# A change to a kernel

A Trainium2 kernel in Tile for eight cores. Each change is traced through the code before it is run; then its result is given, and at the end why.

## The inputs

From the reference program:

~~~python
kernel_name = 'mk_seq_postln_d1_jaxref_r8_a663a2'
~~~

The reference program's inputs, by name, type and shape, before any split over the cores:

~~~text
L0_attn_x: bfloat16 [1, 2048, 256]
L0_attn_Wq: bfloat16 [256, 256]
L0_attn_Wkv_down: bfloat16 [256, 64]
L0_attn_Wk_up: bfloat16 [64, 256]
L0_attn_Wv_up: bfloat16 [64, 256]
L0_ffn_gate_w: bfloat16 [16, 256]
L0_ffn_w1: bfloat16 [16, 176, 256]
L0_ffn_w2: bfloat16 [16, 256, 176]
L0_ffn_w3: bfloat16 [16, 176, 256]
L0_ffn_sw1: bfloat16 [352, 256]
L0_ffn_sw2: bfloat16 [256, 352]
L0_ffn_sw3: bfloat16 [352, 256]
~~~

## The kernel

This version passes the check below. Lines that stand in the diff are not repeated here, as marked.

~~~python
import numpy as np
import ml_dtypes
import concourse.bass as bass
import concourse.tile as tile
from concourse import mybir
BF = mybir.dt.bfloat16
F32 = mybir.dt.float32
FR = mybir.dt.float32r
U32 = mybir.dt.uint32
ACT = mybir.ActivationFunctionType
ALU = mybir.AluOpType
ALL = [list(range(8))]
AXES = ("core_a", "core_b", "hbm")
SHIFT = 80.0
def input_shard_spec():
    return {
        "L0_attn_Wq": (None, AXES),
        "L0_attn_Wk_up": (None, AXES),
        "L0_attn_Wv_up": (None, AXES),
        "L0_ffn_w1": (AXES, None, None),
        "L0_ffn_w2": (AXES, None, None),
        "L0_ffn_w3": (AXES, None, None),
        "L0_ffn_sw1": (AXES, None),
        "L0_ffn_sw2": (None, AXES),
        "L0_ffn_sw3": (AXES, None),
    }
def _rope_table():
    freqs = 1.0 / 10000.0 ** (np.arange(0, 12, 2, dtype=np.float32) / 12)
    emb = np.arange(2048, dtype=np.float32)[:, None] * freqs[None, :].astype(np.float32)
    c, s = np.cos(emb), np.sin(emb)
    t = np.zeros((2048, 32), np.float32)
    t[:, :4] = 1.0
    t[:, 4:16:2] = c
    t[:, 5:16:2] = c
    t[:, 18:24] = -s
# ... lines 36 to 73 stand in the diff
        nc.scalar.dma_start(out=wu[:, 0:32], in_=ins["L0_attn_Wk_up"][:, :])
        nc.scalar.dma_start(out=wu[:, 32:64], in_=ins["L0_attn_Wv_up"][:, :])
        wall = cp.tile([128, 2, 96], BF, name="wall")
# ... lines 77 to 109 stand in the diff
            nc.gpsimd.memset(t[:], 1.0)
            nc.gpsimd.affine_select(t[:], t[:], pattern=[[-1, 128]], compare_op=ALU.is_equal, fill=0.0, base=0, channel_multiplier=1)
        qk = cp.tile([128, 16, 4, 64], BF, name="qk")
        nc.gpsimd.memset(qk[:, :, :, 48:64], 0.0)
        nc.gpsimd.memset(qk[:, :, 0:2, 48:49], -SHIFT)
        nc.gpsimd.memset(qk[:, :, 2:4, 48:50], 1.0)
        va = cp.tile([128, 16, 98], FR, name="va")
        vz = cp.tile([128, 49], F32, name="vz")
        nc.gpsimd.memset(vz[:], 0.0)
        nc.gpsimd.memset(vz[:, 16:17], 1.0)
        for h in range(2):
            nc.gpsimd.tensor_copy(va[:, :, 49 * h + 16:49 * h + 49], vz[:, 16:49].unsqueeze(1).broadcast_to([128, 16, 33]))
        iota = cp.tile([128, 16], F32, name="iota")
        nc.gpsimd.iota(iota[:], pattern=[[1, 16]], base=0, channel_multiplier=0, allow_small_or_imprecise_dtypes=True)
        mhalf = cp.tile([128, 1], F32, name="mhalf")
# ... lines 125 to 163 stand in the diff
            tab = rope[:, js, :].unsqueeze(2)
# ... lines 165 to 248 stand in the diff
        w13 = cp.tile([128, 8, 2, 2, 396], BF, name="w13")
        w2T = cp.tile([128, 8, 3, 256], BF, name="w2T")
# ... lines 251 to 265 stand in the diff
                    nc.tensor.transpose(pw[:, c, 128 * h:128 * h + 128], w2n[:, h, 128 * c:128 * c + 128], idb[:])
# ... lines 267 to 272 stand in the diff
            nc.vector.tensor_copy(gT[:], pg[:])
            with tc.collective(replica_groups=ALL, shared_outs=[w13[:], w2T[:], w2L[:]], sems=1) as cc:
                (recv,) = cc.sems
                inc = cc.remote_dma_broadcast_einops(w13[:].rearrange("p r a h c -> p r (a h c)"), s13[:].rearrange("p a h c -> p (a h c)"), remote_sem=recv, repeat="R p f -> S p R f")
                inc += cc.remote_dma_broadcast_einops(w2T[:].rearrange("p r c d -> p r (c d)"), s2[:].rearrange("p c d -> p (c d)"), remote_sem=recv, repeat="R p f -> S p R f")
# ... lines 278 to 409 stand in the diff
~~~

## The check

Each version is built for the chip and then run in the instruction-level simulator with its race detector on. The run must end, and the outputs must be finite and agree with the reference within bounds. A version can fail by a data race, a semaphore race, a deadlock, NaN or inf, wrong values, a read of memory that it has not written, or a refusal by the build. The simulator fills memory that was never written with NaN and refuses most reads of bytes that still belong to an earlier tile. Tile gives a tile its slot at its first write; tiles of one tag take their slots in the order in which the code first writes them, while other ready work may be reordered; a deadlock over slots is found when the kernel is built.

## Change 1, to the kernel above

~~~diff
--- before.py
+++ after.py
@@ -36,38 +36,32 @@
     t[:, 26:32] = s
     return np.ascontiguousarray(t.reshape(16, 128, 32).transpose(1, 0, 2))
 def _selectors():
-    i = np.arange(384)
-    within = np.where(i < 176, 0, np.where(i < 352, 1, -1))
-    e = np.concatenate([np.where(within < 0, 16, 2 * r + within) for r in range(8)] + [np.full(96, 16)])
+    e = np.zeros((8, 3, 128), np.int64)
+    for r in range(8):
+        e[r, 0], e[r, 1] = 2 * r, 2 * r + 1
+        e[r, 2, 0:48], e[r, 2, 48:96], e[r, 2, 96:128] = 2 * r, 2 * r + 1, 16
+    e = e.reshape(-1)
     return (e[None, :] == np.arange(17)[:, None]).astype(ml_dtypes.bfloat16)
-def weave(main, side, every):
-    n = 0
-    alive = True
-    for _ in main:
-        n += 1
-        if alive and n % every == 0:
-            alive = next(side, "end") != "end"
-    for _ in side:
-        pass
 def kernel(tc, ins, outs):
     nc = tc.nc
     x = ins["L0_attn_x"]
-    out = outs[0]
-    pid = nc.sync.partition_id()
+    out = outs[0].rearrange("b s d -> (b s) d")
+    xf = x.rearrange("b s d -> (b s) d")
     rope_d = nc.inline_tensor(_rope_table(), name="ropetab")
     sel_d = nc.inline_tensor(_selectors(), name="seltab")
+    g_dram = nc.dram_tensor("g_dram", [2, 16, 128], BF)
     with (
         tc.sbuf_pool(name="const", bufs=1) as cp,
         tc.sbuf_pool(name="work", bufs=2) as wp,
-        tc.sbuf_pool(name="pbuf", bufs=6) as ppool,
+        tc.sbuf_pool(name="pbuf", bufs=8) as ppool,
         tc.psum_pool(name="ps_s", bufs=3) as ps_s,
         tc.psum_pool(name="ps_o", bufs=2) as ps_o,
         tc.psum_pool(name="ps_m", bufs=2) as ps_m,
         tc.psum_pool(name="ps_y", bufs=1) as ps_y,
+        tc.manual_schedule(engines={mybir.EngineType.PE, mybir.EngineType.Activation, mybir.EngineType.SP}),
     ):
-        x_sb = cp.tile([128, 16, 256], BF, name="x_sb")
-        xv = x.rearrange("b (t p) d -> p (b t) d", p=128)
-        nc.sync.dma_start(out=x_sb[:, 0:4, :], in_=xv[:, 0:4, :])
+        xT = cp.tile([128, 2, 2048], BF, name="xT")
+        nc.sync.dma_start_transpose(out=xT[:, :, 0:512], in_=xf[0:512, :])
         wd = cp.tile([128, 2, 64], BF, name="wd")
         nc.scalar.dma_start(out=wd[:], in_=ins["L0_attn_Wkv_down"].rearrange("(h p) l -> p h l", p=128))
         wu = cp.tile([64, 64], BF, name="wu")
@@ -77,33 +71,37 @@
         wlo = cp.tile([128, 2, 64], BF, name="wlo")
         nc.scalar.dma_start(out=wall[:, :, 0:32], in_=ins["L0_attn_Wq"].rearrange("(h p) c -> p h c", p=128))
         rope = cp.tile([128, 16, 32], F32, name="rope")
-        nc.sync.dma_start(out=rope[:], in_=rope_d[:, :, :])
-        for j in range(1, 4):
-            nc.sync.dma_start(out=x_sb[:, 4 * j:4 * j + 4, :], in_=xv[:, 4 * j:4 * j + 4, :])
+        nc.scalar.dma_start(out=rope[:, 0:4, :], in_=rope_d[:, 0:4, :])
+        nc.sync.dma_start_transpose(out=xT[:, :, 512:1024], in_=xf[512:1024, :])
+        nc.scalar.dma_start(out=rope[:, 4:16, :], in_=rope_d[:, 4:16, :])
+        for j in (2, 3):
+            nc.sync.dma_start_transpose(out=xT[:, :, 512 * j:512 * j + 512], in_=xf[512 * j:512 * j + 512, :])
         nat = {}
         for nm, snm in (("w1", "sw1"), ("w3", "sw3")):
             t = cp.tile([128, 3, 256], BF, name=nm + "n")
             tl = cp.tile([12, 256], BF, name=nm + "l")
-            flat = ins["L0_ffn_" + nm].rearrange("e i d -> (e i) d")
+            w = ins["L0_ffn_" + nm]
             sh = ins["L0_ffn_" + snm]
-            nc.sync.dma_start(out=t[:, 0:2, :], in_=flat[0:256, :].rearrange("(c p) d -> p c d", p=128))
-            nc.sync.dma_start(out=t[0:96, 2, :], in_=flat[256:352, :])
+            nc.sync.dma_start(out=t[:, 0:2, :], in_=w[:, 0:128, :].rearrange("e p d -> p e d"))
+            nc.sync.dma_start(out=t[0:48, 2, :], in_=w[0, 128:176, :])
+            nc.sync.dma_start(out=t[48:96, 2, :], in_=w[1, 128:176, :])
             nc.sync.dma_start(out=t[96:128, 2, :], in_=sh[0:32, :])
             nc.sync.dma_start(out=tl[:], in_=sh[32:44, :])
             nat[nm] = (t, tl)
         w2n = cp.tile([128, 2, 396], BF, name="w2n")
         for h in range(2):
-            nc.sync.dma_start(
-                out=w2n[:, h, 0:352].rearrange("p (e i) -> p e i", e=2),
-                in_=ins["L0_ffn_w2"][:, 128 * h:128 * h + 128, :].rearrange("e p i -> p e i"),
-            )
+            src = ins["L0_ffn_w2"][:, 128 * h:128 * h + 128, :].rearrange("e p i -> p e i")
+            nc.sync.dma_start(out=w2n[:, h, 0:256].rearrange("p (e i) -> p e i", e=2), in_=src[:, :, 0:128])
+            nc.sync.dma_start(out=w2n[:, h, 256:352].rearrange("p (e i) -> p e i", e=2), in_=src[:, :, 128:176])
         nc.sync.dma_start(out=w2n[:, :, 352:396], in_=ins["L0_ffn_sw2"].rearrange("(h p) i -> p h i", p=128))
         gw = cp.tile([16, 256], BF, name="gw")
         nc.sync.dma_start(out=gw[:], in_=ins["L0_ffn_gate_w"][:, :])
-        sel = cp.tile([128, 3168], BF, name="sel")
-        xo = cp.tile([128, 2, 256], BF, name="xo")
-        xov = x.rearrange("b (h r p) d -> (b r) p h d", h=2, r=8)
-        nc.sync.dma_start(out=xo[:], in_=xov[bass.ds(pid, 1)].rearrange("o p h d -> (o p) h d"))
+        pid = nc.sync.partition_id()
+        xo = [cp.tile([n, 256], BF, name=f"xo{i}") for i, n in enumerate((128, 64, 64))]
+        for t, (t0, n) in zip(xo, ((0, 128), (1024, 64), (1536, 64))):
+            v = xf[t0:t0 + 8 * n, :].rearrange("(r p) d -> r p d", r=8)
+            nc.sync.dma_start(out=t[:], in_=v[bass.ds(pid, 1)].rearrange("o p d -> (o p) d"))
+        sel = cp.tile([128, 3072], BF, name="sel")
         idb = cp.tile([128, 128], BF, name="idb")
         idf = cp.tile([128, 128], F32, name="idf")
         for t in (idb, idf):
@@ -125,39 +123,32 @@
         nc.gpsimd.memset(mhalf[:], -0.5)
         nc.gpsimd.memset(sel[:], 0.0)
         nc.sync.dma_start(out=sel[0:17, :], in_=sel_d[:, :])
-        gts = []
-        for hf in range(2):
-            gt = cp.tile([128, 128], BF, name=f"gt{hf}")
-            nc.gpsimd.memset(gt[:], 0.0)
-            gts.append(gt)
-        pd = ps_m.tile([64, 256], BF, name="pd", tag="m")
-        for h in range(2):
-            nc.tensor.transpose(pd[:, 128 * h:128 * h + 128], wd[:, h, :], idb[:])
-        wdT = cp.tile([64, 256], BF, name="wdT")
-        nc.vector.tensor_copy(wdT[:], pd[:])
-        pf = ps_m.tile([128, 2, 64], F32, name="pf", tag="m")
-        for h in range(2):
-            nc.tensor.matmul(pf[:, h, :], wdT[:, 128 * h:128 * h + 128], wu[:], start=True, stop=True)
-        nc.vector.tensor_copy(wall[:, :, 32:96], pf[:])
-        nc.vector.tensor_tensor(wlo[:], pf[:], wall[:, :, 32:96], ALU.subtract)
+        gt = cp.tile([128, 64], BF, name="gt")
+        nc.gpsimd.memset(gt[:], 0.0)
+        gb = [cp.tile([128, 8, 3, n], BF, name=f"gb{i}") for i, n in enumerate((128, 64, 64))]
+        for i in range(2):
+            nc.gpsimd.memset(gb[i][96:128, :, 2, :], 0.5)
+        def fold_weights():
+            pd = ps_m.tile([64, 256], BF, name="pd", tag="m")
+            for h in range(2):
+                nc.tensor.transpose(pd[:, 128 * h:128 * h + 128], wd[:, h, :], idb[:])
+            wdT = cp.tile([64, 256], BF, name="wdT")
+            nc.vector.tensor_copy(wdT[:], pd[:])
+            pf = ps_m.tile([128, 2, 64], F32, name="pf", tag="m")
+            for h in range(2):
+                nc.tensor.matmul(pf[:, h, :], wdT[:, 128 * h:128 * h + 128], wu[:], start=True, stop=True)
+            nc.vector.tensor_copy(wall[:, :, 32:96], pf[:])
+            nc.vector.tensor_tensor(wlo[:], pf[:], wall[:, :, 32:96], ALU.subtract)
         qT = cp.tile([128, 2048], BF, name="qT")
         kT = cp.tile([128, 2048], BF, name="kT")
-        def prep(j):
+        def qkv(j):
             js = slice(4 * j, 4 * j + 4)
-            xT = wp.tile([128, 2, 512], BF, name="xT")
-            pt = ps_m.tile([128, 2, 512], BF, name="pt", tag="m")
-            for i in range(4):
-                for h in range(2):
-                    nc.tensor.transpose(pt[:, h, 128 * i:128 * i + 128], x_sb[:, 4 * j + i, 128 * h:128 * h + 128], idb[:])
-            nc.vector.tensor_copy(xT[:], pt[:])
-            yield
             pq = ps_m.tile([128, 4, 96], F32, name="pq", tag="m")
             for i in range(4):
                 for h in range(2):
-                    xt = xT[:, h, 128 * i:128 * i + 128]
+                    xt = xT[:, h, 512 * j + 128 * i:512 * j + 128 * i + 128]
                     nc.tensor.matmul(pq[:, i, :], xt, wall[:, h, :], start=h == 0, stop=False)
                     nc.tensor.matmul(pq[:, i, 32:96], xt, wlo[:, h, :], start=False, stop=h == 1)
-            nc.scalar.copy(va[:, js, :].rearrange("p t (h c) -> p t h c", h=2)[:, :, :, 0:16], pq[:, :, 64:96].rearrange("p t (h c) -> p t h c", h=2))
             src = pq[:, :, 0:64].rearrange("p t (h c) -> p t h c", h=4)
             a = wp.tile([128, 4, 4, 16], F32, name="ra")
             b = wp.tile([128, 4, 4, 16], F32, name="rb")
@@ -165,84 +156,87 @@
             nc.vector.tensor_tensor(a[:], src, tab[:, :, :, 0:16].broadcast_to([128, 4, 4, 16]), ALU.mult)
             nc.vector.tensor_tensor(b[:, :, :, 0::2], src[:, :, :, 1::2], tab[:, :, :, 16:24].broadcast_to([128, 4, 4, 8]), ALU.mult)
             nc.vector.tensor_tensor(b[:, :, :, 1::2], src[:, :, :, 0::2], tab[:, :, :, 24:32].broadcast_to([128, 4, 4, 8]), ALU.mult)
+            nc.scalar.copy(va[:, js, :].rearrange("p t (h c) -> p t h c", h=2)[:, :, :, 0:16], pq[:, :, 64:96].rearrange("p t (h c) -> p t h c", h=2))
             nc.vector.tensor_tensor(a[:], a[:], b[:], ALU.add)
             nc.vector.tensor_copy(qk[:, js, :, 0:16], a[:])
             nc.vector.tensor_tensor(qk[:, js, 0:2, 16:32], a[:, :, 0:2, :], qk[:, js, 0:2, 0:16], ALU.subtract)
             nc.vector.tensor_tensor(qk[:, js, 2:4, 32:48], a[:, :, 2:4, :], qk[:, js, 2:4, 0:16], ALU.subtract)
             nc.vector.tensor_copy(qk[:, js, 0:2, 32:48], qk[:, js, 0:2, 0:16])
             nc.vector.tensor_copy(qk[:, js, 2:4, 16:32], qk[:, js, 2:4, 0:16])
-            yield
+        def qk_turn(j):
             pr = ps_m.tile([128, 2, 512], BF, name="pr", tag="m")
-            for s in range(2):
+            for s in (1, 0):
                 for i in range(4):
                     nc.tensor.transpose(pr[:, s, 128 * i:128 * i + 128], qk[:, 4 * j + i, 2 * s:2 * s + 2].rearrange("p h c -> p (h c)"), idb[:])
+            nc.vector.tensor_copy(kT[:, 512 * j:512 * j + 512], pr[:, 1, :])
             nc.vector.tensor_copy(qT[:, 512 * j:512 * j + 512], pr[:, 0, :])
-            nc.vector.tensor_copy(kT[:, 512 * j:512 * j + 512], pr[:, 1, :])
-            yield
-        o_send = [cp.tile([128, 8, 34], F32, name=f"o_send{h}") for h in range(2)]
-        o_recv = [cp.tile([128, 8, 34], F32, name=f"o_recv{h}") for h in range(2)]
-        def attend(j):
-            po = [ps_o.tile([49, 512], F32, name="po", tag="o") for _ in range(2)]
-            groups = [[(kb, 0, 512, 0)] for kb in range(4 * j + 1)]
-            groups.append([(4 * j + 1, 0, 384, 128), (4 * j + 3, 384, 128, 384)])
-            groups.append([(4 * j + 2, 0, 256, 256)])
-            count = [0, 0]
-            total = 2 * (4 * j + 4)
-            def scores(g):
+        o_send = [cp.tile([n, 8, 34], F32, name=f"o_send{i}") for i, n in enumerate((128, 64, 64))]
+        o_recv = [cp.tile([n, 8, 34], F32, name=f"o_recv{i}") for i, n in enumerate((128, 64, 64))]
+        class Block:
+            def __init__(self, j):
+                self.j = j
+                self.groups = [[(4 * j + 1, 0, 384, 128), (4 * j + 3, 384, 128, 384)], [(4 * j + 2, 0, 256, 256)]]
+                self.groups += [[(kb, 0, 512, 0)] for kb in range(4 * j, -1, -1)]
+                self.count = [0, 0]
+                self.total = 2 * (4 * j + 4)
+                self.po = None
+            def scores(self, g):
+                j = self.j
                 width = sum(s[2] for s in g)
-                ps = []
-                for h in range(2):
-                    s_ps = ps_s.tile([128, 512], F32, name="s_ps", tag="s")
-                    for kb, off, w, qo in g:
+                s_ps = [ps_s.tile([128, 512], F32, name="s_ps", tag="s") for _ in range(2)]
+                for kb, off, w, qo in g:
+                    for h in range(2):
                         nc.tensor.matmul(
-                            s_ps[:, off:off + w],
+                            s_ps[h][:, off:off + w],
                             kT[64 * h:64 * h + 50, 128 * kb:128 * kb + 128],
                             qT[64 * h:64 * h + 50, 512 * j + qo:512 * j + 512],
                             start=True, stop=True, tile_position=(64 * h, 0),
                         )
+                ps = []
+                for h in range(2):
                     p_sb = ppool.tile([128, 512], FR, name="p_sb", tag="p")
-                    nc.scalar.activation(p_sb[:, 0:width], s_ps[:, 0:width], ACT.Exp, scale=0.25)
+                    nc.scalar.activation(p_sb[:, 0:width], s_ps[h][:, 0:width], ACT.Exp, scale=0.25)
                     for kb, off, w, qo in g:
                         if kb >= 4 * j:
                             seg = p_sb[:, off:off + 128]
                             nc.gpsimd.affine_select(seg, seg, pattern=[[1, 128]], compare_op=ALU.is_ge, fill=0.0, base=0, channel_multiplier=-1)
                     ps.append(p_sb)
                 return ps
-            def values(g, ps):
+            def values(self, g, ps):
+                if self.po is None:
+                    self.po = [ps_o.tile([49, 512], F32, name="po", tag="o") for _ in range(2)]
                 for kb, off, w, qo in g:
                     for h in range(2):
                         for z in range(2):
                             nc.tensor.matmul(
-                                po[z][:, qo:512],
+                                self.po[z][:, qo:512],
                                 va[64 * z:64 * z + 64, kb, 17 * h:17 * h + 49],
                                 ps[h][64 * z:64 * z + 64, off:off + w],
-                                start=count[z] == 0, stop=count[z] == total - 1,
+                                start=self.count[z] == 0, stop=self.count[z] == self.total - 1,
                                 tile_position=(64 * z, 0), skip_group_check=True,
                             )
-                            count[z] += 1
-            prev = None
-            for g in groups:
-                ps = scores(g)
-                if prev is not None:
-                    values(*prev)
-                prev = (g, ps)
-                yield
-            values(*prev)
-            o_sb = wp.tile([49, 512], F32, name="o_sb")
-            nc.scalar.copy(o_sb[:], po[0][:])
-            nc.vector.tensor_tensor(o_sb[:], o_sb[:], po[1][:], ALU.add)
-            ot = ps_m.tile([128, 4, 64], F32, name="ot", tag="m")
-            for i in range(4):
-                nc.tensor.transpose(ot[:, i, 0:49], o_sb[:, 128 * i:128 * i + 128], idf[0:49, 0:49])
-            dst = o_send[j // 2][:, 4 * (j % 2):4 * (j % 2) + 4, :].rearrange("p s (h c) -> p s h c", h=2)
-            nc.vector.tensor_copy(dst[:, :, 0, :], ot[:, :, 0:17])
-            nc.vector.tensor_copy(dst[:, :, 1, :], ot[:, :, 32:49])
-            yield
-        def exchange(hf):
-            with tc.collective(replica_groups=ALL, shared_outs=[o_recv[hf][:]], sems=1) as cc:
+                            self.count[z] += 1
+            def evacuate(self):
+                self.oa = wp.tile([49, 512], F32, name="oa")
+                ob = wp.tile([49, 512], F32, name="ob")
+                nc.scalar.copy(self.oa[:], self.po[0][:])
+                nc.vector.tensor_copy(ob[:], self.po[1][:])
+                nc.vector.tensor_tensor(self.oa[:], self.oa[:], ob[:], ALU.add)
+            def turn(self):
+                j = self.j
+                n = 128 if j < 2 else 64
+                m = 512 // n
+                ot = ps_m.tile([n, m, 64], F32, name="ot", tag="m")
+                for i in range(m):
+                    nc.tensor.transpose(ot[:, i, 0:49], self.oa[:, n * i:n * i + n], idf[0:49, 0:49])
+                dst = o_send[max(j - 1, 0)][:, (4 * j if j < 2 else 0):(4 * j + 4 if j < 2 else 8), :].rearrange("p s (h c) -> p s h c", h=2)
+                src = ot[:].rearrange("p s (h c) -> p s h c", h=2)[:, :, :, 0:17]
+                nc.vector.tensor_copy(dst, src)
+        def exchange(i):
+            with tc.collective(replica_groups=ALL, shared_outs=[o_recv[i][:]], sems=1) as cc:
                 (recv,) = cc.sems
-                inc = cc.remote_dma_broadcast_einops(o_recv[hf][:], o_send[hf][:], remote_sem=recv, rearrange="R p S f -> S p R f")
-                cc.wait_inc(recv, inc, acquire=[o_recv[hf][:]])
+                inc = cc.remote_dma_broadcast_einops(o_recv[i][:], o_send[i][:], remote_sem=recv, rearrange="R p S f -> S p R f")
+                cc.wait_inc(recv, inc, acquire=[o_recv[i][:]])
         s13 = cp.tile([128, 2, 2, 396], BF, name="s13")
         s2 = cp.tile([128, 3, 256], BF, name="s2")
         s2l = cp.tile([12, 256], BF, name="s2l")
@@ -251,15 +245,15 @@
         w2L = cp.tile([96, 256], BF, name="w2L")
         gT = cp.tile([128, 2, 16], BF, name="gT")
         w13L = cp.tile([128, 2, 2, 8, 12], BF, name="w13L")
-        def prep_weights():
-            for k, nm in enumerate(("w1", "w3")):
-                t, tl = nat[nm]
-                pw = ps_m.tile([128, 2, 512], BF, name="pw", tag="m")
-                for h in range(2):
-                    for c in range(3):
-                        nc.tensor.transpose(pw[:, h, 128 * c:128 * c + 128], t[:, c, 128 * h:128 * h + 128], idb[:])
-                    nc.tensor.transpose(pw[:, h, 384:396], tl[:, 128 * h:128 * h + 128], idb[0:12, 0:12])
-                nc.vector.tensor_copy(s13[:, k], pw[:, :, 0:396])
+        def turn_w13(k):
+            t, tl = nat[("w1", "w3")[k]]
+            pw = ps_m.tile([128, 2, 512], BF, name="pw", tag="m")
+            for h in range(2):
+                for c in range(3):
+                    nc.tensor.transpose(pw[:, h, 128 * c:128 * c + 128], t[:, c, 128 * h:128 * h + 128], idb[:])
+                nc.tensor.transpose(pw[:, h, 384:396], tl[:, 128 * h:128 * h + 128], idb[0:12, 0:12])
+            nc.vector.tensor_copy(s13[:, k], pw[:, :, 0:396])
+        def turn_w2():
             pw = ps_m.tile([128, 4, 256], BF, name="pw2", tag="m")
             for h in range(2):
                 for c in range(3):
@@ -267,6 +261,7 @@
                 nc.tensor.transpose(pw[0:12, 3, 128 * h:128 * h + 128], w2n[:, h, 384:396], idb[:])
             nc.vector.tensor_copy(s2[:], pw[:, 0:3, :])
             nc.vector.tensor_copy(s2l[:], pw[0:12, 3, :])
+        def gather_weights():
             pg = ps_m.tile([128, 2, 16], BF, name="pg", tag="m")
             for h in range(2):
                 nc.tensor.transpose(pg[:, h, :], gw[:, 128 * h:128 * h + 128], idb[0:16, 0:16])
@@ -278,132 +273,246 @@
                 inc += cc.remote_dma_broadcast_einops(w2L[:], s2l[:], remote_sem=recv, repeat="R p f -> S (R p) f")
                 cc.wait_inc(recv, inc, acquire=[w13[:], w2T[:], w2L[:]])
             nc.gpsimd.tensor_copy(w13L[:], w13[:, :, :, :, 384:396].rearrange("p r k h c -> p k h r c"))
-        fin_s = [cp.tile([128, 256], BF, name=f"fin_s{h}") for h in range(2)]
-        fin_r = [cp.tile([128, 8, 256], BF, name=f"fin_r{h}") for h in range(2)]
-        def layernorm(dst, src):
+        def layernorm(dst, src, n):
             st = wp.tile([128, 6], F32, name="st")
-            nc.vector.bn_stats(st[:], src)
+            nc.vector.bn_stats(st[0:n], src)
             mv = wp.tile([128, 2], F32, name="mv")
-            nc.vector.bn_aggr(mv[:], st[:])
+            nc.vector.bn_aggr(mv[0:n], st[0:n])
             ve = wp.tile([128, 1], F32, name="ve")
-            nc.vector.tensor_scalar(ve[:], mv[:, 1:2], 1e-5, None, ALU.add)
+            nc.vector.tensor_scalar(ve[0:n], mv[0:n, 1:2], 1e-5, None, ALU.add)
             rs = wp.tile([128, 1], F32, name="rs")
-            nc.gpsimd.tensor_tensor(rs[:], ve[:], mhalf[:], ALU.pow)
-            nc.vector.tensor_scalar(dst, src, mv[:, 0:1], rs[:], ALU.subtract, ALU.mult)
-        def w13c(k, r, c, h):
-            return w13[:, r, k, h, 128 * c:128 * c + 128] if r < 8 else w13L[:, k, h].rearrange("p r c -> p (r c)")
-        chunks = [(r, c) for r in range(8) for c in range(3)] + [(8, 0)]
-        def moe(hf, silu):
-            half = 1.0 if silu else 0.5
-            o = o_recv[hf][:].rearrange("p r (h c) -> p r h c", h=2)
-            rl = wp.tile([128, 8, 2, 1], F32, name="rl")
-            nc.vector.reciprocal(rl[:], o[:, :, :, 16:17])
-            xr = wp.tile([128, 256], F32, name="xr")
-            nc.vector.tensor_tensor(xr[:].rearrange("p (r h c) -> p r h c", r=8, h=2), o[:, :, :, 0:16], rl[:].broadcast_to([128, 8, 2, 16]), ALU.mult)
-            nc.vector.tensor_tensor(xr[:], xr[:], xo[:, hf, :], ALU.add)
-            x1 = wp.tile([128, 256], F32, name="x1")
-            layernorm(x1[:], xr[:])
-            yield
-            px = ps_m.tile([128, 2, 128], F32, name="px", tag="m")
-            for h in range(2):
-                nc.tensor.transpose(px[:, h, :], x1[:, 128 * h:128 * h + 128], idf[:])
-            xh = wp.tile([128, 2, 128], BF, name="xh")
-            xl = wp.tile([128, 2, 128], BF, name="xl")
-            nc.vector.tensor_copy(xh[:], px[:])
-            nc.vector.tensor_tensor(xl[:], px[:], xh[:], ALU.subtract)
-            pl = ps_m.tile([128, 16], F32, name="pl", tag="m")
-            n = 0
-            for t in (xh, xl):
+            nc.gpsimd.tensor_tensor(rs[0:n], ve[0:n], mhalf[0:n], ALU.pow)
+            nc.vector.tensor_scalar(dst, src, mv[0:n, 0:1], rs[0:n], ALU.subtract, ALU.mult)
+        def w13c(k, c, h):
+            return w13[:, c // 3, k, h, 128 * (c % 3):128 * (c % 3) + 128] if c < 24 else w13L[:, k, h].rearrange("p r c -> p (r c)")
+        class Piece:
+            def __init__(self, i, tail):
+                self.i, self.n, self.tail = i, (128, 64, 64)[i], tail
+                n = self.n
+                self.base = (0, 1024, 1536)[i]
+                self.x1 = cp.tile([n, 256], F32, name=f"x1_{i}")
+                self.xh = cp.tile([128, 2, n], BF, name=f"xh_{i}")
+                self.hT = cp.tile([128, 25, n], BF, name=f"hT_{i}")
+                self.fs = cp.tile([n, 256], BF, name=f"fs_{i}")
+                self.fr = cp.tile([n, 8, 256], BF, name=f"fr_{i}")
+                per = 256 // n
+                self.batches = [list(range(c, c + per)) for c in range(0, 24, per)] + [[24]]
+                self.y = None
+            def norm(self):
+                n, i = self.n, self.i
+                o = o_recv[i][:].rearrange("p r (h c) -> p r h c", h=2)
+                rl = wp.tile([n, 8, 2, 1], F32, name=f"rl{i}")
+                nc.vector.reciprocal(rl[:], o[:, :, :, 16:17])
+                xr = wp.tile([n, 256], F32, name=f"xr{i}")
+                nc.vector.tensor_tensor(xr[:].rearrange("p (r h c) -> p r h c", r=8, h=2), o[:, :, :, 0:16], rl[:].broadcast_to([n, 8, 2, 16]), ALU.mult)
+                nc.vector.tensor_tensor(xr[:], xr[:], xo[i][:], ALU.add)
+                layernorm(self.x1[:], xr[:], n)
+            def turn(self):
+                n = self.n
+                px = ps_m.tile([128, 2, 128], F32, name="px", tag="m")
                 for h in range(2):
-                    nc.tensor.matmul(pl[:], t[:, h, :], gT[:, h, :], start=n == 0, stop=n == 3)
-                    n += 1
-            lg = wp.tile([128, 16], F32, name="lg")
-            nc.vector.tensor_copy(lg[:], pl[:])
-            m8 = wp.tile([128, 8], F32, name="m8")
-            i8 = wp.tile([128, 8], U32, name="i8")
-            nc.vector.max(m8[:], lg[:])
-            nc.vector.max_index(i8[:], m8[:], lg[:])
-            nm = wp.tile([128, 1], F32, name="nm")
-            nc.vector.tensor_scalar(nm[:], m8[:, 0:1], -1.0, None, ALU.mult)
-            eg = wp.tile([128, 16], F32, name="eg")
-            se = wp.tile([128, 1], F32, name="se")
-            nc.scalar.activation(eg[:], lg[:], ACT.Exp, bias=nm[:], accum_out=se[:])
-            fi = wp.tile([128, 2], F32, name="fi")
-            nc.vector.tensor_copy(fi[:], i8[:, 0:2])
-            mk = wp.tile([128, 16], F32, name="mk")
-            nc.vector.tensor_scalar(mk[:], iota[:], fi[:, 0:1], None, ALU.is_equal)
-            nc.vector.scalar_tensor_tensor(mk[:], iota[:], fi[:, 1:2], mk[:], ALU.is_equal, ALU.add)
-            re = wp.tile([128, 1], F32, name="re")
-            nc.vector.reciprocal(re[:], se[:])
-            nc.vector.tensor_scalar(mk[:], mk[:], re[:], half, ALU.mult, ALU.mult)
-            g = wp.tile([128, 17], BF, name="g")
-            nc.vector.memset(g[:, 16:17], half)
-            nc.vector.tensor_tensor(g[:, 0:16], eg[:], mk[:], ALU.mult)
-            pgt = ps_m.tile([17, 128], BF, name="pgt", tag="m")
-            nc.tensor.transpose(pgt[:], g[:], idb[:])
-            gt = gts[hf]
-            nc.vector.tensor_copy(gt[0:17, :], pgt[:])
-            yield
-            y = ps_y.tile([128, 256], F32, name="y", tag="y")
-            hT = wp.tile([128, 25, 128], BF, name="hT")
-            step = 4 if silu else 2
-            for c0 in range(0, 25, step):
-                cs = list(range(c0, min(c0 + step, 25)))
+                    nc.tensor.transpose(px[:, h, 0:n], self.x1[:, 128 * h:128 * h + 128], idf[0:n, 0:n])
+                self.xl = wp.tile([128, 2, n], BF, name=f"xl{self.i}")
+                nc.vector.tensor_copy(self.xh[:], px[:, :, 0:n])
+                nc.vector.tensor_tensor(self.xl[:], px[:, :, 0:n], self.xh[:], ALU.subtract)
+            def gate(self):
+                n, i = self.n, self.i
+                pl = ps_m.tile([n, 16], F32, name="pl", tag="m")
+                k = 0
+                for t in (self.xh, self.xl):
+                    for h in range(2):
+                        nc.tensor.matmul(pl[:], t[:, h, :], gT[:, h, :], start=k == 0, stop=k == 3)
+                        k += 1
+                lg = wp.tile([n, 16], F32, name=f"lg{i}")
+                nc.vector.tensor_copy(lg[:], pl[:])
+                m8 = wp.tile([n, 8], F32, name=f"m8{i}")
+                i8 = wp.tile([n, 8], U32, name=f"i8{i}")
+                nc.vector.max(m8[:], lg[:])
+                nm = wp.tile([n, 1], F32, name=f"nm{i}")
+                nc.vector.tensor_scalar(nm[:], m8[:, 0:1], -1.0, None, ALU.mult)
+                nc.vector.max_index(i8[:], m8[:], lg[:])
+                self.eg = wp.tile([n, 16], F32, name=f"eg{i}")
+                self.se = wp.tile([n, 1], F32, name=f"se{i}")
+                fi = wp.tile([n, 2], F32, name=f"fi{i}")
+                nc.vector.tensor_copy(fi[:], i8[:, 0:2])
+                self.mk = wp.tile([n, 16], F32, name=f"mk{i}")
+                nc.vector.tensor_scalar(self.mk[:], iota[0:n], fi[:, 0:1], None, ALU.is_equal)
+                nc.vector.scalar_tensor_tensor(self.mk[:], iota[0:n], fi[:, 1:2], self.mk[:], ALU.is_equal, ALU.add)
+                self.lg, self.nm = lg, nm
+            def gate_exp(self):
+                n, i = self.n, self.i
+                nc.scalar.activation(self.eg[:], self.lg[:], ACT.Exp, bias=self.nm[:], accum_out=self.se[:])
+                re = wp.tile([n, 1], F32, name=f"re{i}")
+                nc.vector.reciprocal(re[:], self.se[:])
+                nc.vector.tensor_scalar(self.mk[:], self.mk[:], re[:], 0.5, ALU.mult, ALU.mult)
+                self.g = wp.tile([n, 17], BF, name=f"g{i}")
+                nc.vector.memset(self.g[:, 16:17], 0.5)
+                nc.vector.tensor_tensor(self.g[:, 0:16], self.eg[:], self.mk[:], ALU.mult)
+            def gate_turn(self):
+                n, i = self.n, self.i
+                pgt = ps_m.tile([17, n], BF, name="pgt", tag="m")
+                nc.tensor.transpose(pgt[:], self.g[:], idb[0:n, 0:n])
+                nc.vector.tensor_copy(gt[0:17, :], pgt[:]) if self.tail else self.spread(pgt)
+            def spread(self, pgt):
+                n, i = self.n, self.i
+                gs = wp.tile([16, n], BF, name=f"gs{i}")
+                nc.vector.tensor_copy(gs[:], pgt[0:16, :])
+                gd = g_dram[i][:, 0:n]
+                nc.sync.dma_start(out=gd, in_=gs[:])
+                gv = gd.rearrange("(r w) t -> r w t", w=2)
+                for w in range(2):
+                    nc.sync.dma_start(out=gb[i][:, :, w, :], in_=gv[:, w, :].unsqueeze(0).broadcast_to([128, 8, n]))
+                for w in range(2):
+                    nc.sync.dma_start(out=gb[i][48 * w:48 * w + 48, :, 2, :], in_=gv[:, w, :].unsqueeze(0).broadcast_to([48, 8, n]))
+            def spread_pe(self, b):
+                n, i = self.n, self.i
+                pg = ps_m.tile([128, 8, n], F32, name="pgb", tag="m")
+                for c in range(8):
+                    nc.tensor.matmul(pg[:, c, :], sel[:, 128 * (8 * b + c):128 * (8 * b + c) + 128], gt[:], start=True, stop=True)
+                nc.scalar.copy(gb[i][:].rearrange("p r w t -> p (r w) t")[:, 8 * b:8 * b + 8, :], pg[:])
+            def up(self, b):
+                n, i = self.n, self.i
+                cs = self.batches[b]
+                m = 96 if cs[0] == 24 else 128
                 nn = len(cs)
-                if silu:
-                    h1 = ps_s.tile([128, 4, 128], F32, name="h1", tag="s")
-                    h3 = ps_o.tile([128, 4, 128], F32, name="h3", tag="o")
-                    h1, h3 = h1[:, 0:nn], h3[:, 0:nn]
+                per = 256 // n
+                if self.tail and b % 5 >= 2:
+                    u = ps_s.tile([128, 2, per, n], F32, name="u", tag="s")
                 else:
-                    u = ps_m.tile([128, 2, 2, 128], F32, name="u", tag="m")
-                    h1, h3 = u[:, 0, 0:nn], u[:, 1, 0:nn]
-                for k, dst in ((0, h1), (1, h3)):
+                    u = ps_m.tile([128, 2, per, n], F32, name="u", tag="m")
+                for k in range(2):
                     for c in cs:
-                        m = 96 if c == 24 else 128
                         for h in range(2):
-                            nc.tensor.matmul(dst[0:m, c - c0, :], w13c(k, *chunks[c], h), xh[:, h, :], start=h == 0, stop=h == 1)
-                pgb = ps_m.tile([128, 4, 128], F32, name="pgb", tag="m")
-                for c in cs:
-                    m = 96 if c == 24 else 128
-                    nc.tensor.matmul(pgb[0:m, c - c0, :], sel[:, 128 * c:128 * c + m], gt[:], start=True, stop=True)
-                m = 96 if c0 == 24 else 128
-                uu = wp.tile([128, 4, 128], BF, name="uu", tag="uu")
-                if silu:
-                    nc.scalar.activation(uu[0:m, 0:nn], h1[0:m], ACT.Silu)
+                            nc.tensor.matmul(u[0:m, k, c - cs[0], :], w13c(k, c, h), self.xh[:, h, :], start=h == 0, stop=h == 1)
+                h1, h3 = u[0:m, 0, 0:nn], u[0:m, 1, 0:nn]
+                hT = self.hT[0:m, cs[0]:cs[0] + nn, :]
+                th = wp.tile([128, per, n], BF, name=f"th{i}", bufs=3)[0:m, 0:nn]
+                uu = wp.tile([128, per, n], BF, name=f"uu{i}", bufs=3)[0:m, 0:nn]
+                nc.scalar.activation(th, h1, ACT.Tanh, scale=0.5)
+                nc.vector.scalar_tensor_tensor(uu, th, 1.0, h1, ALU.add, ALU.mult)
+                if m == 96:
+                    nc.vector.scalar_tensor_tensor(hT, uu, 0.5, h3, ALU.mult, ALU.mult)
                 else:
-                    th = wp.tile([128, 2, 128], BF, name="th", tag="th")
-                    nc.scalar.activation(th[0:m, 0:nn], h1[0:m], ACT.Tanh, scale=0.5)
-                    nc.vector.scalar_tensor_tensor(uu[0:m, 0:nn], th[0:m, 0:nn], 1.0, h1[0:m], ALU.add, ALU.mult)
-                nc.vector.tensor_tensor(uu[0:m, 0:nn], uu[0:m, 0:nn], h3[0:m], ALU.mult)
-                nc.vector.tensor_tensor(hT[0:m, c0:c0 + nn, :], uu[0:m, 0:nn], pgb[0:m, 0:nn], ALU.mult)
-                for c in cs:
-                    r, cc = chunks[c]
-                    if r < 8:
-                        nc.tensor.matmul(y[:], hT[:, c, :], w2T[:, r, cc, :], start=c == 0, stop=False)
+                    nc.vector.tensor_tensor(uu, uu, h3, ALU.mult)
+                    g = gb[i][:].rearrange("p r w t -> p (r w) t")[:, cs[0]:cs[0] + nn, :]
+                    nc.vector.tensor_tensor(hT, uu, g, ALU.mult)
+            def down(self, b):
+                n, i = self.n, self.i
+                if self.y is None:
+                    shape = [128, 256] if n == 128 else [128, 2, n]
+                    self.y = ps_o.tile(shape, F32, name="y", tag="o") if self.tail else ps_y.tile(shape, F32, name="y", tag="y")
+                for c in self.batches[b]:
+                    hT = self.hT[:, c, :] if c < 24 else self.hT[0:96, c, :]
+                    w2 = w2T[:, c // 3, c % 3, :] if c < 24 else w2L[:]
+                    if n == 128:
+                        nc.tensor.matmul(self.y[:], hT, w2, start=c == 0, stop=c == 24)
                     else:
-                        nc.tensor.matmul(y[:], hT[0:96, c, :], w2L[:], start=False, stop=True)
-                yield
-            x2 = wp.tile([128, 256], F32, name="x2")
-            nc.vector.tensor_tensor(x2[:], x1[:], y[:], ALU.add)
-            layernorm(fin_s[hf][:], x2[:])
-            yield
-        def finish(hf):
-            with tc.collective(replica_groups=ALL, shared_outs=[fin_r[hf][:]], sems=1) as cc:
-                (recv,) = cc.sems
-                inc = cc.remote_dma_broadcast_einops(fin_r[hf][:], fin_s[hf][:], remote_sem=recv, repeat="R p f -> S p R f")
-                cc.wait_inc(recv, inc, acquire=[fin_r[hf][:]])
-            nc.sync.dma_start(out=out.rearrange("b (h r p) d -> h p (b r) d", h=2, r=8)[hf], in_=fin_r[hf][:])
-        def run(g):
-            for _ in g:
-                pass
-        run(prep(0))
-        weave(attend(0), prep(1), 1)
-        prep_weights()
-        weave(attend(1), prep(2), 2)
-        exchange(0)
-        weave(attend(2), prep(3), 2)
-        weave(attend(3), moe(0, False), 1)
-        exchange(1)
-        finish(0)
-        run(moe(1, True))
-        finish(1)
+                        for h in range(2):
+                            nc.tensor.matmul(self.y[:, h, :], w2[:, 128 * h:128 * h + 128], hT, start=c == 0 and h == 0, stop=c == 24 and h == 1, skip_group_check=True)
+            def close(self):
+                n, i = self.n, self.i
+                y = self.y
+                if n == 64:
+                    ys = wp.tile([128, 2, n], F32, name=f"ys{i}")
+                    nc.scalar.copy(ys[:], y[:])
+                    y = ps_m.tile([n, 256], F32, name="yt", tag="m")
+                    for h in range(2):
+                        nc.tensor.transpose(y[:, 128 * h:128 * h + 128], ys[:, h, :], idf[:])
+                x2 = wp.tile([n, 256], F32, name=f"x2{i}")
+                nc.vector.tensor_tensor(x2[:], self.x1[:], y[:], ALU.add)
+                layernorm(self.fs[:], x2[:], n)
+            def publish(self):
+                n, i = self.n, self.i
+                with tc.collective(replica_groups=ALL, shared_outs=[self.fr[:]], sems=1) as cc:
+                    (recv,) = cc.sems
+                    inc = cc.remote_dma_broadcast_einops(self.fr[:], self.fs[:], remote_sem=recv, repeat="R p f -> S p R f")
+                    cc.wait_inc(recv, inc, acquire=[self.fr[:]])
+                nc.sync.dma_start(out=out[self.base:self.base + 8 * n, :].rearrange("(r p) d -> p r d", r=8), in_=self.fr[:])
+        P = [Piece(0, False), Piece(1, False), Piece(2, True)]
+        blocks = [Block(j) for j in range(4)]
+        steps = [(bl, g) for bl in blocks for g in bl.groups]
+        last = {}
+        for n, (bl, g) in enumerate(steps):
+            last[bl.j] = n
+        side = []
+        def add(step, fn, *a):
+            side.append((step, fn, a))
+        def add_piece(p, step):
+            add(step, p.turn)
+            add(step + 1, p.gate)
+            add(step + 3, p.gate_exp)
+            add(step + 4, p.gate_turn)
+            nb = len(p.batches)
+            for b in range(nb + 1):
+                if b < nb:
+                    add(step + 4, p.up, b)
+                if b:
+                    add(step + 4, p.down, b - 1)
+            add(step + 4, p.close)
+            add(step + 4, p.publish)
+        add(0, turn_w13, 0)
+        add(0, qk_turn, 1)
+        add(1, turn_w13, 1)
+        add(2, qkv, 2)
+        add(3, turn_w2)
+        add(4, gather_weights)
+        add(5, qk_turn, 2)
+        add(8, qkv, 3)
+        add(last[1] + 2, lambda: (blocks[1].turn(), exchange(0), P[0].norm()))
+        add(last[1] + 3, qk_turn, 3)
+        add_piece(P[0], last[1] + 8)
+        side1 = list(side)
+        side.clear()
+        add(last[2] + 2, lambda: (blocks[2].turn(), exchange(1), P[1].norm()))
+        add_piece(P[1], last[2] + 9)
+        side2 = list(side)
+        queues = [side1, side2]
+        def pop(step, k):
+            for _ in range(k):
+                for q in queues:
+                    if q and q[0][0] <= step:
+                        _, fn, a = q.pop(0)
+                        fn(*a)
+                        break
+        fold_weights()
+        qkv(0)
+        qkv(1)
+        qk_turn(0)
+        LOOK = 2
+        ready = {}
+        for n in range(LOOK):
+            ready[n] = steps[n][0].scores(steps[n][1])
+        for n, (bl, g) in enumerate(steps):
+            if n + LOOK < len(steps):
+                pop(n, 1)
+                ready[n + LOOK] = steps[n + LOOK][0].scores(steps[n + LOOK][1])
+            pop(n, 1 if n > last[1] else 0)
+            bl.values(g, ready.pop(n))
+            if n == last[bl.j]:
+                bl.evacuate()
+                if bl.j == 0:
+                    side1.insert(0, (n + 2, bl.turn, ()))
+        pop(10 ** 6, 2)
+        blocks[3].turn()
+        exchange(2)
+        P[2].norm()
+        while any(queues):
+            pop(10 ** 6, 1)
+        p = P[2]
+        p.turn()
+        p.gate()
+        p.up(0)
+        p.gate_exp()
+        p.up(1)
+        p.up(2)
+        p.gate_turn()
+        p.up(3)
+        for b in range(3):
+            p.spread_pe(b)
+        for b in range(4, 7):
+            p.up(b)
+            p.down(b - 4)
+        for b in range(3, 7):
+            p.down(b)
+        p.close()
+        p.publish()
~~~

### Trace

**Step 1. The diff, hunk by hunk.**
- `_selectors`: 24 chunks of 128 columns replace the old packing. `weave` is gone.
- Setup: `g_dram` is new, `pbuf` grows to 8, `tc.manual_schedule` covers PE, Activation and SP, and `xT` is filled by DMA transposes instead of PE.
- - Loads: `w1`, `w3` and `w2` are split per expert at 128 and 48 rows (columns for `w2`). `xo` becomes three tiles, and `sel` shrinks to 3072 columns.
- `gt` becomes one [128, 64] tile. New `gb[0..2]`, with a memset for `i in range(2)` only.
- `qkv`, `qk_turn`, `Block`: diagonal groups come first, and `po` is allocated on the first `values`.
- `o_send`/`o_recv` come as three pieces, sized 128, 64 and 64.
- Weight turning is split into functions.
- `Piece`: norm, gate, `spread` or `spread_pe`, `up`, `down`, `close`, `publish`.
- Driver: `side1` and `side2` queues, LOOK = 2, then a handwritten tail for `P[2]`.

**Step 2. Chunk layout.** Do the selector, the weights and the gates agree? `e[r, 2, 0:48]` is expert 2r, 48:96 is 2r+1 and 96:128 is row 16. `t[0:48, 2]`, `t[48:96, 2]` and `t[96:128, 2]` use the same split, and `w2n` puts 2×128 columns at 0:256, 2×48 at 256:352 and the shared 44 at 352:396. 8·3·128 = 3072 matches `sel`. The leftover is 12·8 = 96 rows, which `up` scales by 0.5 on the `m == 96` path. The layouts agree.

**Step 3. PSUM.** The pools take 3+2+2+1 = 8 banks. `u` is 2·256·4 = 2048 bytes, `pgb` 8·64·4 = 2048, and `ot` at n = 64 is 8·64·4 = 2048. Each fits one bank.

**Step 4. Accumulation into `po` with the diagonal first.** The first matmul writes columns 128:512 with `start=True`. Does the later write of columns 0:128 add to stale data? The Trainium skill's PSUM page states that the first flag clears the whole 2 KiB bank over the written quadrants, and that a matmul without it overwrites where the bit is clear. Every matmul writes the same 49 rows. Columns 0:128 are first reached with kb = 4j, bits clear, and are overwritten; later ones add. `po[0]` and `po[1]` are two banks, so the row tiles do not share one. The same rule covers `down` at n = 64: h = 1 at c = 0 has no start, but its bits were cleared by h = 0.

**Step 5. Driver by hand.** Groups number 3, 7, 11 and 15, so `last` = 2, 9, 20, 35.
- n=0 pops `turn_w13(0)`. n=1 pops `qk_turn(1)` and then issues `scores(3)`, the first group of block 1, so qT/kT 512:1024 are written before.
- n=2 pops `turn_w13(1)`, evacuates block 0 and inserts its turn at 4. n=3 pops nothing.
- n=4 to 8 pop block 0's turn, `qkv(2)`, `turn_w2`, `gather_weights` and `qk_turn(2)`. `scores(10)`, the first of block 2, follows `qk_turn(2)` at n=8.
- n=9 pops `qkv(3)`, n=11 block 1's turn with `exchange(0)`, n=12 `qk_turn(3)`. `scores(21)` comes at n=19.
- `P[0]` goes turn (17), gate (18), `gate_exp` (20), `gate_turn` (21), then the `up` and `down` calls.

Every score reads columns already produced. Side 1 is always eligible before side 2 from step 22 on, so `P[1]` follows `P[0]` and `ps_y` is free.

**Step 6. Slots.** `p_sb`: three groups of two live, 6 of 8. `oa`: by n=35 block 2's is still unturned and block 3's takes the other slot; blocks 0 and 1 have been turned, so 2 of 2. PE and Activation run in code order, and each `ps_m` tile's last reader stands in the function that fills it. No cycle over slots shows.

**Step 7. `g_dram`.** `spread` writes `gd` from `gs`, then reads it four times on SP. The DMA page says that two DMAs on one queue are not ordered, so only a semaphore from Tile would do it. Whether Tile tracks a plain DRAM tensor is not decided by the printed lines. This stays open as a possible race.

**Step 8. Who writes `gb` before `up` reads it?** For `i` = 0 and 1, `gate_turn` calls `spread`, which fills w = 0, w = 1 and rows 0:96 of w = 2; the memset fills rows 96:128. `add_piece` places `gate_turn` before the first `up`. Those two are covered.

For `gb[2]` there is no memset (`for i in range(2)`), and with `tail` true `gate_turn` writes only `gt[0:17, :]`. The sole writer is `spread_pe`: `nc.scalar.copy(gb[i][:]...[:, 8 * b:8 * b + 8, :], pg[:])`.

The tail order is `p.turn()`, `p.gate()`, `p.up(0)`, `p.gate_exp()`, `p.up(1)`, `p.up(2)`, `p.gate_turn()`, `p.up(3)`, and only then `p.spread_pe(b)` for b = 0..2.

With n = 64, `per` = 4 and `batches` = six fours plus [24]. `up(0)` has cs = 0..3 and m = 128, so it takes the else branch: `g = gb[i][:]...[:, 0:4, :]` followed by `nc.vector.tensor_tensor(hT, uu, g, ALU.mult)`. Is that multiply put off for the tail? `up` has one test on `self.tail`, and it picks the PSUM pool for `u` only; the multiply is unconditional.

So batches 0 to 3 (chunks 0..15) read `gb[2]` before any instruction in code order writes it. Dependencies follow code order, so the later `spread_pe` copy would wait on the reads as a write after read. It is not their producer. Batches 4 and 5 read after `spread_pe`; batch 6 needs no gate.

**Step 9. Can a reorder save it?** The vector engine is not in the manual list, so its work may move, but a dependency is not reversed: the read precedes the write on the same bytes. `spread_pe` also cannot run earlier on PE, since PE keeps code order. `gb[2]` has a slot only from its first write, so the read meets a tile without one, or NaN bytes.

**Step 10. Remaining places.** The vector operations in `up` take at most one PSUM input each (`h1` or `h3`). `close` at n = 64 transposes [128, 64] to [64, 128] with the full `idf`, which fits. `o_send[max(j - 1, 0)]` gives 0, 0, 1, 2. The layout of the DMA transposes into `xT` depends on a builder call that is not shown.

**Step 11. Weighing.** The read of `gb[2]` in `up(0)` to `up(3)` of the tail piece is certain on every schedule, while the DRAM round trip is only possible. The version should be stopped for reading a tile nobody has written yet. If that read were let through, NaN would reach `hT` and the last 512 tokens.

Verdict before the run: it reads memory that it has not written, or goes out of bounds (chance of passing: 4 in 100).

### Result

The version read memory that it had not written, or went out of bounds.

~~~text
concourse.bass_interp.WorkerFailure: Worker process crashed during simulation: 1 (exit code 1), 2 (exit code 1), 3 (exit code 1), 4 (exit code 1), 5 (exit code 1), 6 (exit code 1), 8 (exit code 1)
Worker 1 raised RuntimeError: Attempt to read data for sbuf tensor gb2_190 (id: 32) accessed memory that's uninitialized
(The other workers' errors are in this exception's `raised`, and on stderr.)
~~~

## Trying a fix

Step 8 found it: `gb2` in worker 1's message is `gb[2]`, which the tail's `up(0)` multiplies by before `spread_pe(0)` fills it. The gate product has to follow the three `spread_pe` calls. Moving it into the tail's `down` keeps the early `up` calls.

~~~diff
--- before.py
+++ after.py
@@ -393,4 +393,6 @@
                 if m == 96:
                     nc.vector.scalar_tensor_tensor(hT, uu, 0.5, h3, ALU.mult, ALU.mult)
+                elif self.tail:
+                    nc.vector.tensor_tensor(hT, uu, h3, ALU.mult)
                 else:
                     nc.vector.tensor_tensor(uu, uu, h3, ALU.mult)
@@ -402,4 +404,9 @@
                     shape = [128, 256] if n == 128 else [128, 2, n]
                     self.y = ps_o.tile(shape, F32, name="y", tag="o") if self.tail else ps_y.tile(shape, F32, name="y", tag="y")
+                if self.tail and self.batches[b][0] < 24:
+                    cs = self.batches[b]
+                    hs = self.hT[:, cs[0]:cs[0] + len(cs), :]
+                    g = gb[i][:].rearrange("p r w t -> p (r w) t")[:, cs[0]:cs[0] + len(cs), :]
+                    nc.vector.tensor_tensor(hs, hs, g, ALU.mult)
                 for c in self.batches[b]:
                     hT = self.hT[:, c, :] if c < 24 else self.hT[0:96, c, :]
~~~

Every tail `down` stands after all three `spread_pe` calls, so chunks 0 to 23 of `gb[2]` are written before the product reads them. `hT` holds the same BF rounding that `uu` held, and chunk 24 keeps its 0.5. No tile is added, and `u` is released without the gate. The open risk is one that the crash may have hidden: the `g_dram` round trip of step 7, or a race later in the tail. Chance of passing: 80 in 100.

The patched version passed the check.

The patched version passed, so the gate product in the tail's `down` cures the fault; it was not run on a chip. `hT` itself holds the ungated product, so no intermediate tile has to live longer. The early `up` calls stay. What it gives up is that the tail's gate product for batches 4 and 5 now stands later in the code, in their `down` calls. The run does not test the two hunks apart.

## Why change 1 failed

The deciding rule is that dependencies follow code order: a later write cannot become the producer of an earlier read. It comes from the order in which the instructions are written, on any engine. Before the change, `moe` filled `gt` ahead of its chunk loop, and each loop turn issued the `pgb` matmuls ahead of the multiply that read `pgb`, so the gate always had a producer.

A chip would be harmed as well. By the code, `hT` for 16 of 25 chunks would be scaled by leftover SBUF bytes, which spoils output rows 1536 to 2047.

The trace in hindsight. Step 8 decided it, and step 9 rightly ruled out rescue by reordering. Two doubts were left open on unseen builder behaviour: the `g_dram` round trip of step 7 and the DMA-transpose layout of step 10. The patched version keeps both pieces of code and passes with the race detector on. The check therefore objects to neither; that result does not settle the chip.

To carry over. When a tail path is reordered by hand so that work starts before its gates exist, list the writers of each gate buffer for that path alone and check that, for every read, writes that cover all the bytes it reads stand before it. If the read is postponed, either count the intermediates that must stay live against their buffers or park them in a tile that already lives long enough.
